# A change to a kernel

A Trainium2 kernel in Tile for eight cores. Each change is traced through the code before it is run; then its result is given, and at the end why.

## The inputs

From the reference program:

~~~python
kernel_name = 'mk_seq_preln_d1_jaxref_r4_cf9b87'
~~~

The reference program's inputs, by name, type and shape, before any split over the cores:

~~~text
L0_attn_input_tensor: bfloat16 [4, 1024, 256]
L0_attn_ln_gamma: bfloat16 [256]
L0_attn_ln_beta: bfloat16 [256]
L0_attn_W_in: bfloat16 [256, 1160]
L0_attn_b_in: bfloat16 [1160]
L0_attn_A_log: bfloat16 [8]
L0_attn_D_skip: bfloat16 [8]
L0_attn_dt_bias: bfloat16 [8]
L0_attn_W_out: bfloat16 [512, 256]
L0_attn_b_out: bfloat16 [256]
L0_ffn_Wr: bfloat16 [8, 256]
L0_ffn_br: bfloat16 [8]
L0_ffn_Wl1: bfloat16 [8, 256, 1024]
L0_ffn_bl1: bfloat16 [8, 1024]
L0_ffn_Wl2: bfloat16 [8, 512, 256]
L0_ffn_bl2: bfloat16 [8, 256]
L0_ffn_biases_N: bfloat16 [8]
~~~

## The kernel

This version passes the check below. Parts that the changes do not touch are left out, as marked.

~~~python
import concourse.bass as bass
from concourse import mybir
from concourse.libnrt import PhysicalAddress
from concourse.replica_groups import get_dma_mask_from_physical, logical_to_physical_core_id
F32 = mybir.dt.float32
BF = mybir.dt.bfloat16
ACT = mybir.ActivationFunctionType
OP = mybir.AluOpType
EPS = 1e-5
CAP = 64
NT = 4
ORDERED = {mybir.EngineType.PE, mybir.EngineType.Activation, mybir.EngineType.DVE, mybir.EngineType.Pool}
def input_shard_spec():
    return {"L0_attn_input_tensor": (("core_a", "core_b"), "hbm", None)}
def kernel(tc, ins, outs):
    nc = tc.nc
    V, S, G, PE = nc.vector, nc.scalar, nc.gpsimd, nc.tensor
    out = outs[0]
    x = ins["L0_attn_input_tensor"]
    W_in, W_out = ins["L0_attn_W_in"], ins["L0_attn_W_out"]
    Wl1, Wl2 = ins["L0_ffn_Wl1"], ins["L0_ffn_Wl2"]
    with (
        tc.sbuf_pool(name="const", bufs=1) as cp,
        tc.sbuf_pool(name="work", bufs=2) as wp,
        tc.psum_pool(name="ps", bufs=1) as pp,
    ):
        def ps_t():
            return pp.tile([128, 1024], BF, tag="pt", name="pt", bufs=2)
        def ps_m(shape=(128, 512)):
            return pp.tile(list(shape), F32, tag="mm", name="mm", bufs=6)
        x_sb = cp.tile([128, NT, 256], BF, name="x_sb")
# ... lines 32 to 34 left out
        w_in = cp.tile([128, 2, 1160], BF, name="w_in")
        w_inv = W_in[:, :].rearrange("(k p) n -> p k n", p=128)
        nc.scalar.dma_start(out=w_in[:, :, 512:1160], in_=w_inv[:, :, 512:1160])
        vec = cp.tile([4, 128], BF, name="vec")
        nc.sync.dma_start(out=vec[0:2, :], in_=ins["L0_attn_ln_gamma"][:].rearrange("(k p) -> k p", p=128))
        nc.sync.dma_start(out=vec[2:4, :], in_=ins["L0_attn_ln_beta"][:].rearrange("(k p) -> k p", p=128))
        srow = cp.tile([1, 32], BF, name="srow")
        nc.sync.dma_start(out=srow[:, 0:8], in_=ins["L0_attn_A_log"][:].unsqueeze(0))
        nc.sync.dma_start(out=srow[:, 8:16], in_=ins["L0_attn_D_skip"][:].unsqueeze(0))
        hp = cp.tile([128, 256], BF, name="hp")
        V.memset(hp[:], 0.0)
        ones = cp.tile([128, 512], BF, name="ones")
        V.memset(ones[:], 1.0)
        o128 = ones[:, 0:128]
        mhalf = cp.tile([128, 4], F32, name="mhalf")
        V.memset(mhalf[:], -0.5)
        one1 = cp.tile([128, 1], F32, name="one1")
        V.memset(one1[:], 0.0)
        brow = cp.tile([128, 1160], BF, name="brow")
        V.memset(brow[:], 0.0)
        nc.sync.dma_start(out=brow[0:1, :], in_=ins["L0_attn_b_in"][:].unsqueeze(0))
        nc.sync.dma_start(out=brow[1:2, 1152:1160], in_=ins["L0_attn_dt_bias"][:].unsqueeze(0))
        w_cc = cp.tile([128, 2, 128], BF, name="w_cc")
        b_cc = cp.tile([128, 128], BF, name="b_cc")
        V.memset(b_cc[:], 0.0)
        for g in range(2):
            nc.sync.dma_start(out=w_cc[:, :, g * 64 : (g + 1) * 64], in_=w_inv[:, :, 1088:1152])
            nc.sync.dma_start(out=b_cc[0:1, g * 64 : (g + 1) * 64], in_=ins["L0_attn_b_in"][1088:1152].unsqueeze(0))
        nc.sync.dma_start(out=w_in[:, :, 0:512], in_=w_inv[:, :, 0:512])
        w_out = cp.tile([128, 4, 256], BF, name="w_out")
        nc.sync.dma_start(out=w_out[:], in_=W_out[:, :].rearrange("(k p) n -> p k n", p=128))
        bl2 = cp.tile([8, 256], BF, name="bl2")
        nc.sync.dma_start(out=bl2[:], in_=ins["L0_ffn_bl2"][:, :])
        wl1 = cp.tile([128, 8, 2, 1024], BF, name="wl1")
        wl2 = cp.tile([128, 8, 4, 256], BF, name="wl2")
        def load_experts(q, part):
            if part & 1:
                nc.sync.dma_start(
                    out=wl1[:, 2 * q : 2 * q + 2, :, :],
                    in_=Wl1[2 * q : 2 * q + 2, :, :].rearrange("e (k p) n -> p e k n", p=128),
                )
            if part & 2:
                nc.sync.dma_start(
                    out=wl2[:, 2 * q : 2 * q + 2, :, :],
                    in_=Wl2[2 * q : 2 * q + 2, :, :].rearrange("e (k p) n -> p e k n", p=128),
                )
        vec2 = cp.tile([64, 128], BF, name="vec2")
        wr = cp.tile([8, 256], BF, name="wr")
        bo = cp.tile([128, 272], BF, name="bo")
# ... lines 84 to 91 left out
        ident = cp.tile([128, 128], BF, name="ident")
        triU = cp.tile([128, 128], BF, name="triU")
        triS = cp.tile([128, 128], BF, name="triS")
        m1 = cp.tile([128, 128], BF, name="m1")
        triX = cp.tile([128, 128, 8], BF, name="triX")
        iotaX = cp.tile([128, 64, 8], BF, name="iotaX")
        st = cp.tile([128, NT, 6], F32, name="st")
        mv = cp.tile([128, NT, 2], F32, name="mv")
        rv = cp.tile([128, NT], F32, name="rv")
        u = cp.tile([128, NT, 256], BF, name="u")
        nT = cp.tile([128, 2, 512], BF, name="nT")
        vcol = cp.tile([128, 4], F32, name="vcol")
        bc = cp.tile([128, 16], F32, name="bc")
        eA = cp.tile([128, 8], F32, name="eA")
        D_bc = cp.tile([128, 8], BF, name="D_bc")
        dmy = cp.tile([128, 1], F32, name="dmy")
        dt = cp.tile([128, NT, 8], F32, name="dt")
        a = cp.tile([128, NT, 8], BF, name="a")
        ecs = cp.tile([128, 152], F32, name="ecs")
        dtw = cp.tile([128, 2, NT, 8], F32, name="dtw")
        xwF = cp.tile([128, NT, 8, 64], BF, name="xwF")
        DI = cp.tile([128, 8, 128], BF, name="DI")
        xs = cp.tile([128, NT, 8, 64], BF, name="xs")
        xw = cp.tile([128, 3, 8, 64], BF, name="xw")
        dtx = cp.tile([128, NT, 8, 64], BF, name="dtx")
        Bt = cp.tile([128, NT, 64], BF, name="Bt")
        BT = cp.tile([64, 512], BF, name="BT")
        CT = cp.tile([128, 512], BF, name="CT")
        dec = cp.tile([128, NT, 4], F32, name="dec")
        pdec = cp.tile([128, NT, 4], F32, name="pdec")
        H = cp.tile([128, 3, 256], F32, name="H")
        hb = cp.tile([128, NT, 256], BF, name="hb")
        Fb = cp.tile([128, 256], BF, name="Fb")
        aU = cp.tile([128, NT, 128, 8], BF, name="aU")
        M = cp.tile([128, NT, 8, 128], BF, name="M")
        sz = cp.tile([128, NT, 512], BF, name="sz")
        r1 = cp.tile([128, NT], F32, name="r1")
        nm1 = cp.tile([128, NT], F32, name="nm1")
        base = cp.tile([128, NT, 256], F32, name="base")
        vcol2 = cp.tile([128, 64], F32, name="vcol2")
        wrT = cp.tile([128, 2, 16], BF, name="wrT")
        x1 = cp.tile([128, NT, 256], F32, name="x1")
        n2 = cp.tile([128, NT, 256], BF, name="n2")
        ga = [[cp.tile([128, 4, 512], BF, name=f"ga{hf}{j}") for j in range(2)] for hf in range(2)]
        def x2_of(c):
            return ga[c // 2][0][:, 0, c % 2 * 256 : c % 2 * 256 + 256]
        s2 = cp.tile([128, NT, 6], F32, name="s2")
        m2 = cp.tile([128, NT, 2], F32, name="m2")
        def spin(n, w=512):
            pw = ps_m()
            for _ in range(n):
                PE.matmul(pw[:, 0:w], lhsT=o128, rhs=ones[:, 0:w], start=True, stop=True)
        def spin_in(t, n):
            for _ in range(n):
                PE.matmul(t[:, 0:512], lhsT=o128, rhs=ones[:], start=True, stop=True)
        def tok(k, c):
            return nT[:, k, c * 128 : (c + 1) * 128]
        def proj(dst, c, lo, hi):
            PE.matmul(dst, lhsT=tok(0, c), rhs=w_in[:, 0, lo:hi], start=True, stop=False)
            PE.matmul(dst, lhsT=tok(1, c), rhs=w_in[:, 1, lo:hi], start=False, stop=False)
            PE.matmul(dst, lhsT=o128, rhs=brow[:, lo:hi], start=False, stop=True)
        def rows(t):
            return t.rearrange("p h d -> p (h d)")
        def route(logical, target):
            src, dst = logical_to_physical_core_id(logical), logical_to_physical_core_id(target)
            return PhysicalAddress.from_phys(dst), get_dma_mask_from_physical(src, dst)
# ... lines 158 to 161 left out
        ):
# ... lines 163 to 214 left out
            def x_proj(c):
                px[c] = ps_m()
                proj(px[c][:], c, 512, 1024)
# ... lines 218 to 241 left out
            S.activation(out=ecs[:], in_=pcs[:, 0:152], func=ACT.Exp)
            def ec(b, c):
                return ecs[:, 32 * b + 8 * c : 32 * b + 8 * c + 8]
            def a_tri(q, c):
                q.tensor_tensor(out=aU[:, c], in0=triX[:], in1=a[:, c, :].unsqueeze(1).to_broadcast([128, 128, 8]),
                                op=OP.mult)
# ... lines 248 to 251 left out
            def d_mats(c):
                Ls[c] = wp.tile([128, 8, 128], BF, name="L", bufs=4)
                for g in range(2):
                    pD = ps_m()
                    PE.matmul(pD[:], lhsT=m1[:], rhs=aU[:, c, 64 * g : 64 * g + 64, :].rearrange("p t h -> p (t h)"),
                              start=True, stop=True)
                    S.activation(out=Ls[c][:, :, 64 * g : 64 * g + 64], in_=pD[:].rearrange("p (t h) -> p h t", h=8),
                                 func=ACT.Exp)
# ... lines 260 to 265 left out
            def xw_final(c):
                V.tensor_tensor(out=xwF[:, c], in0=px[c][:].rearrange("p (h d) -> p h d", h=8),
                                in1=dtw[:, 0, c, :].unsqueeze(2).to_broadcast([128, 8, 64]), op=OP.mult)
            def xs_copy(c):
                S.copy(out=rows(xs[:, c]), in_=px[c][:])
            def xw_chunk(c):
                G.tensor_tensor(out=xw[:, c], in0=xs[:, c],
                                in1=dtw[:, 1, c, :].unsqueeze(2).to_broadcast([128, 8, 64]), op=OP.mult)
            def dtx_of(c):
                G.tensor_tensor(out=dtx[:, c], in0=xs[:, c],
                                in1=dt[:, c, :].unsqueeze(2).to_broadcast([128, 8, 64]), op=OP.mult)
# ... lines 277 to 286 left out
            for c in (1, 2, 3):
                for g in range(2):
                    ps = slice(64 * g, 64 * g + 64)
                    G.tensor_copy(out=pdec[ps, c], in_=ecs[ps, 120 + 8 * c + 4 * g : 124 + 8 * c + 4 * g])
            pF = ps_m()
            def final_state(c):
                for g in range(2):
                    PE.matmul(pF[64 * g : 64 * g + 64, 0:256], lhsT=Bt[:, c, :],
                              rhs=rows(xwF[:, c, 4 * g : 4 * g + 4, :]), start=(c == 0), stop=(c == 3))
            final_state(0)
            final_state(1)
            pB = ps_m()
            for k in range(2):
                PE.matmul(pB[0:64, :], lhsT=w_in[:, k, 1024:1088], rhs=nT[:, k, :], start=(k == 0), stop=False)
            PE.matmul(pB[0:64, :], lhsT=brow[:, 1024:1088], rhs=ones[:], start=False, stop=True)
            final_state(2)
            final_state(3)
            S.copy(out=Fb[:], in_=pF[:, 0:256])
            S.copy(out=BT[:], in_=pB[0:64, :])
            V.tensor_copy(out=dec[0:64], in_=ecs[0:64, 64:96].rearrange("p (c h) -> p c h", h=8)[:, :, 0:4])
            V.tensor_copy(out=dec[64:128], in_=ecs[64:128, 64:96].rearrange("p (c h) -> p c h", h=8)[:, :, 4:8])
            a_tri(V, 1)
            a_tri(V, 2)
            V.tensor_copy(out=wl1[0:1, 2:8:2, 0, 0:1], in_=Fb[0:1, 0:3].unsqueeze(2))
            V.tensor_copy(out=wl2[0:1, 0:8:2, 0, 0:1], in_=Fb[0:1, 0:4].unsqueeze(2))
            load_experts(0, 2)
            for q in (1, 2, 3):
                load_experts(q, 3)
            pC = ps_m()
            for k in range(2):
                PE.matmul(pC[:], lhsT=w_cc[:, k, :], rhs=nT[:, k, :], start=(k == 0), stop=False)
            PE.matmul(pC[:], lhsT=b_cc[:], rhs=ones[:], start=False, stop=True)
            S.copy(out=CT[:], in_=pC[:])
            Gms = {}
            def gram(c):
                cs = slice(c * 128, (c + 1) * 128)
                pG = ps_m()
                PE.matmul(pG[:, 0:128], lhsT=BT[:, cs], rhs=CT[0:64, cs], start=True, stop=True)
                Gms[c] = wp.tile([128, 128], BF, name="Gm", bufs=3)
                V.tensor_tensor(out=Gms[c][:], in0=pG[:, 0:128], in1=triU[:], op=OP.mult)
            def m_mul(q, c):
                q.tensor_tensor(out=M[:, c, :, :], in0=Ls[c][:],
                                in1=Gms[c][:].unsqueeze(1).to_broadcast([128, 8, 128]), op=OP.mult)
            def h4(t):
                return t.rearrange("p (h d) -> p h d", h=4)
            pSs = {}
            def state_mm(c):
                pSs[c] = ps_m()
                for g in range(2):
                    PE.matmul(pSs[c][64 * g : 64 * g + 64, 0:256], lhsT=Bt[:, c, :],
                              rhs=rows(xw[:, c, 4 * g : 4 * g + 4, :]), start=True, stop=True)
            def state(c):
                if c == 0:
                    V.tensor_copy(out=H[:, 0, :], in_=pSs[c][:, 0:256])
                else:
                    state_decay(V, c)
                    state_add(c)
            hds = {}
            def state_decay(q, c):
                hds[c] = wp.tile([128, 4, 64], F32, name="ht", bufs=5)
                q.tensor_tensor(out=hds[c][:], in0=h4(H[:, c - 1, :]),
                                in1=dec[:, c, :].unsqueeze(2).to_broadcast([128, 4, 64]), op=OP.mult)
            def state_add(c):
                V.tensor_tensor(out=H[:, c, :], in0=rows(hds[c][:]), in1=pSs[c][:, 0:256], op=OP.add)
            for arm in tc.SwitchCoreId([mybir.EngineType.Pool], n=128):
                if arm.logical % 2:
                    cc.wait_inc(cc.sems[4], route(arm.logical - 1, arm.logical)[1].bit_count(), acquire=[hp[:]])
                else:
                    pa, mask = route(arm.logical, arm.logical + 1)
                    cc.remote_dma(hp[:], Fb[:], remote_sem=cc.sems[4], pid=pa.pnc, routing_id=pa.rid,
                                  dma_engine_mask=mask)
            d_mats(1)
            xs_copy(3)
            state_mm(0)
            d_mats(2)
            gram(0)
            gram(1)
            d_mats(3)
            m_mul(V, 0)
            state(0)
            pz = {}
            def z_proj(c):
                pz[c] = ps_m()
                proj(pz[c][:], c, 0, 512)
            hts = {}
            def hp_decay(c):
                hts[c] = wp.tile([128, 4, 64], F32, name="ht", bufs=5)
                G.tensor_tensor(out=hts[c][:], in0=h4(hp[:]),
                                in1=pdec[:, c, :].unsqueeze(2).to_broadcast([128, 4, 64]), op=OP.mult)
            def make_hb(c, q=V):
                q.tensor_tensor(out=hb[:, c, :], in0=rows(hts[c][:]), in1=H[:, c - 1, :], op=OP.add)
            tis, py, ygs, yTs, pIs, pos_ = {}, {}, {}, {}, {}, {}
            def inter_mm(c):
                cs = slice(c * 128, (c + 1) * 128)
                pIs[c] = [ps_m(), ps_m()]
                for g in range(2):
                    ps = slice(64 * g, 64 * g + 64)
                    st_in = hb[ps, c, :] if c else hp[ps, :]
                    PE.matmul(pIs[c][g][:, 0:256], lhsT=CT[ps, cs], rhs=st_in, start=True, stop=True)
            def inter(c, groups=(0, 1)):
                if 0 in groups:
                    tis[c] = wp.tile([128, 8, 64], BF, name="ti", bufs=4)
                for g in groups:
                    V.tensor_tensor(out=tis[c][:, 4 * g : 4 * g + 4, :], in0=h4(pIs[c][g][:, 0:256]),
                                    in1=ec(0, c)[:, 4 * g : 4 * g + 4].unsqueeze(2).to_broadcast([128, 4, 64]),
                                    op=OP.mult)
            def skip_in(c):
                py[c] = ps_m()
                for h in range(8):
                    PE.matmul(py[c][:, h * 64 : (h + 1) * 64], lhsT=DI[:, h, :], rhs=xs[:, c, h, :], start=(h == 0),
                              stop=False)
            def y_in(c):
                if c not in py:
                    skip_in(c)
                for h in range(8):
                    PE.matmul(py[c][:, h * 64 : (h + 1) * 64], lhsT=M[:, c, h, :], rhs=dtx[:, c, h, :], start=False,
                              stop=False)
            def y_out(c):
                PE.matmul(py[c][:], lhsT=ident[:], rhs=rows(tis[c][:]), start=False, stop=True)
                ygs[c] = wp.tile([128, 512], BF, name="yg")
            def y_gate(c):
                V.tensor_tensor(out=ygs[c][:], in0=py[c][:], in1=sz[:, c, :], op=OP.mult)
            def t_stage(c):
                pt = ps_t()
                for k in range(4):
                    PE.transpose(pt[:, k * 128 : (k + 1) * 128], ygs[c][:, k * 128 : (k + 1) * 128], ident[:])
                yTs[c] = wp.tile([128, 4, 128], BF, name="yT")
                S.copy(out=yTs[c][:].rearrange("p k t -> p (k t)"), in_=pt[:, 0:512])
            def base_of(c):
                if c < 2:
                    S.activation(out=base[:, c, :], in_=x_sb[:, c, :], func=ACT.Identity, scale=r1[:, c : c + 1],
                                 bias=nm1[:, c : c + 1])
                else:
                    G.tensor_scalar(out=base[:, c, :], in0=x_sb[:, c, :], scalar1=r1[:, c : c + 1],
                                    scalar2=nm1[:, c : c + 1], op0=OP.mult, op1=OP.add)
            def z_gate(c):
                S.activation(out=sz[:, c, :], in_=pz[c][:], func=ACT.Silu)
            def o_stage(c):
                po = ps_m()
                for k in range(4):
                    PE.matmul(po[:, 0:256], lhsT=yTs[c][:, k, :], rhs=w_out[:, k, :], start=(k == 0), stop=False)
                PE.matmul(po[:, 0:256], lhsT=o128, rhs=bo[:, 0:256], start=False, stop=True)
                pos_[c] = po
            def x_stage(c):
                V.tensor_tensor(out=x1[:, c, :], in0=pos_[c][:, 0:256], in1=base[:, c, :], op=OP.add)
                V.bn_stats(out=s2[:, c, :], in_=x1[:, c, :])
            def aggr(c):
                V.bn_aggr(out=m2[:, c, :], in_=s2[:, c, :])
            rs = cp.tile([128, NT], F32, name="rs")
            n2T = cp.tile([128, NT, 2, 128], BF, name="n2T")
            mk = cp.tile([128, NT, 8], BF, name="mk")
            sc = cp.tile([128, NT, 8], F32, name="sc")
            pos = cp.tile([128, NT, 8], BF, name="pos")
            gw = cp.tile([128, NT, 8], BF, name="gw")
            P = cp.tile([128, NT, 64, 8], BF, name="P")
            PT = cp.tile([128, 2, 2, 8, 128], BF, name="PT")
            gT = cp.tile([8, 2, 2, 128], BF, name="gT")
            cnt = cp.tile([1, NT, 8], F32, name="cnt")
            top = cp.tile([1, 8], F32, name="top")
            over = cp.tile([1, 1], mybir.dt.int32, name="over")
            def r_stats(c):
                V.tensor_scalar(out=rs[:, c : c + 1], in0=m2[:, c, 1:2], scalar1=EPS, scalar2=None, op0=OP.add)
                G.tensor_tensor(out=rs[:, c : c + 1], in0=rs[:, c : c + 1], in1=mhalf[:, 0:1], op=OP.pow)
            def r_norm(c):
                V.tensor_scalar(out=n2[:, c, :], in0=x1[:, c, :], scalar1=m2[:, c, 0:1], scalar2=rs[:, c : c + 1],
                                op0=OP.subtract, op1=OP.mult)
            def r_trans(c, q=None):
                pt = ps_t()
                for k in range(2):
                    PE.transpose(pt[:, k * 128 : (k + 1) * 128], n2[:, c, k * 128 : (k + 1) * 128], ident[:])
                src = pt[:, 0:256].rearrange("p (k t) -> p k t", k=2)
                if q is S:
                    S.copy(out=n2T[:, c], in_=src)
                else:
                    V.tensor_copy(out=n2T[:, c], in_=src)
            def r_top(c):
                o = ps_m()[:, 0:16]
                PE.matmul(o, lhsT=o128, rhs=bo[:, 256:272], start=True, stop=False)
                for k in range(2):
                    PE.matmul(o, lhsT=n2T[:, c, k, :], rhs=wrT[:, k, :], start=False, stop=(k == 1))
                mx = wp.tile([128, 8], F32, name="mx")
                V.max(out=mx[:], in_=o[:, 8:16])
                V.tensor_tensor(out=mk[:, c, :], in0=o[:, 8:16], in1=mx[:, 1:2].to_broadcast([128, 8]), op=OP.is_ge)
                V.tensor_copy(out=sc[:, c, :], in_=o[:, 0:8])
            def r_rank(c):
                pk = ps_m()
                PE.matmul(pk[:, 0:8], lhsT=triS[:], rhs=mk[:, c, :], start=True, stop=True)
                PE.matmul(pk[:, 8:16], lhsT=o128, rhs=mk[:, c, :], start=True, stop=True)
                V.scalar_tensor_tensor(out=pos[:, c, :], in0=mk[:, c, :], scalar=-256.0, in1=pk[:, 0:8],
                                       op0=OP.mult, op1=OP.add)
                V.tensor_copy(out=cnt[:, c, :], in_=pk[0:1, 8:16])
            def count_over():
                V.max(out=top[:], in_=cnt[:].rearrange("p a b -> p (a b)"))
                V.tensor_scalar(out=over[:], in0=top[:, 0:1], scalar1=CAP + 0.5, scalar2=None, op0=OP.is_gt)
            def r_slots(c):
                V.tensor_tensor(out=P[:, c], in0=iotaX[:], in1=pos[:, c, :].unsqueeze(1).to_broadcast([128, 64, 8]),
                                op=OP.is_equal)
            def r_gates(c):
                ms = wp.tile([128, 8], F32, name="ms")
                sS = wp.tile([128, 1], F32, name="sS")
                th = wp.tile([128, 8], F32, name="th")
                V.scalar_tensor_tensor(out=ms[:], in0=sc[:, c, :], scalar=-0.5, in1=mk[:, c, :],
                                       op0=OP.mult, op1=OP.mult, accum_out=sS[:])
                S.activation(out=th[:], in_=sc[:, c, :], func=ACT.Tanh, bias=sS[:])
                V.tensor_scalar(out=th[:], in0=th[:], scalar1=0.5, scalar2=0.5, op0=OP.mult, op1=OP.add)
                V.tensor_tensor(out=gw[:, c, :], in0=th[:], in1=mk[:, c, :], op=OP.mult)
            def r_gather(c):
                hf, i = c // 2, c % 2
                if i == 0:
                    xgs[hf] = wp.tile([128, 8, 2, 2, 64], BF, name="xg")
                for k in range(2):
                    pg = pp.tile([128, 512], F32, tag="pt", name="pg", bufs=2) if hf else ps_m()
                    PE.matmul(pg[:], lhsT=n2[:, c, k * 128 : (k + 1) * 128], rhs=rows(P[:, c]), start=True, stop=True)
                    src = pg[:].rearrange("p (c e) -> p e c", e=8)
                    if k:
                        S.copy(out=xgs[hf][:, :, k, i, :], in_=src)
                    else:
                        V.tensor_copy(out=xgs[hf][:, :, k, i, :], in_=src)
            def r_pw(c):
                G.tensor_tensor(out=P[:, c], in0=P[:, c], in1=gw[:, c, :].unsqueeze(1).to_broadcast([128, 64, 8]),
                                op=OP.mult)
            def r_pt(hf):
                pt = ps_t()
                for i in range(2):
                    for e in range(8):
                        PE.transpose(pt[64 * i : 64 * i + 64, e * 128 : (e + 1) * 128], P[:, 2 * hf + i, :, e], ident[:])
                for i in range(2):
                    ps = slice(64 * i, 64 * i + 64)
                    S.copy(out=rows(PT[ps, hf, i]), in_=pt[ps, :])
            def r_gt(hf):
                pt = pp.tile([128, 1024], BF, tag="mm", name="gtp", bufs=6)
                for i in range(2):
                    PE.transpose(pt[0:8, i * 128 : (i + 1) * 128], gw[:, 2 * hf + i, :], ident[:])
                S.copy(out=gT[:, hf].rearrange("p i t -> p (i t)"), in_=pt[0:8, 0:256])
            ys, hTs, acc, xgs = {}, {}, {}, {}
            def up(hf, e):
                xe = xgs[hf][:, e].rearrange("p k i c -> p k (i c)")
                pa, pb = ps_m(), ps_m()
                for m in range(4):
                    for k in range(2):
                        PE.matmul(pa[:, m * 128 : (m + 1) * 128], lhsT=wl1[:, e, k, m * 128 : (m + 1) * 128],
                                  rhs=xe[:, k, :], start=(k == 0), stop=(k == 1))
                for m in range(4):
                    for k in range(2):
                        PE.matmul(pb[:, m * 128 : (m + 1) * 128],
                                  lhsT=wl1[:, e, k, 512 + m * 128 : 512 + (m + 1) * 128],
                                  rhs=xe[:, k, :], start=(k == 0), stop=(k == 1))
                hT = hTs[hf, e] = wp.tile([128, 4, 128], BF, name="hT")
                for m in range(4):
                    sa = wp.tile([128, 128], BF, name="sa", bufs=4)
                    j = e * 8 + m
                    S.activation(out=sa[:], in_=pa[:, m * 128 : (m + 1) * 128], func=ACT.Silu,
                                 bias=vcol2[:, j : j + 1])
                    V.scalar_tensor_tensor(out=hT[:, m, :], in0=pb[:, m * 128 : (m + 1) * 128],
                                           scalar=vcol2[:, j + 4 : j + 5], in1=sa[:], op0=OP.add, op1=OP.mult)
            def down(hf, e):
                p = pp.tile([128, 512], F32, tag="pt", name="pd", bufs=2)
                hT = hTs.pop((hf, e))
                for m in range(4):
                    PE.matmul(p[:, 0:256], lhsT=hT[:, m, :], rhs=wl2[:, e, m, :], start=(m == 0), stop=(m == 3))
                ys[hf, e] = wp.tile([128, 256], BF, name="ys", bufs=3)
                S.copy(out=ys[hf, e][:], in_=p[:, 0:256])
            def scat(hf, e):
                if e == 0:
                    acc[hf] = ps_m()
                    for i in range(2):
                        PE.matmul(acc[hf][:, i * 256 : i * 256 + 256], lhsT=gT[:, hf, i, :], rhs=bl2[:], start=(i == 0),
                                  stop=False)
                for i in range(2):
                    PE.matmul(acc[hf][:, i * 256 : i * 256 + 256], lhsT=PT[:, hf, i, e, :], rhs=ys[hf, e][:],
                              start=False, stop=(e == 7 and i == 1))
                if e == 7:
                    V.tensor_tensor(out=ga[hf][0][:, 0, :], in0=acc[hf][:],
                                    in1=x1[:, 2 * hf : 2 * hf + 2, :].rearrange("p c d -> p (c d)"), op=OP.add)
            def overflow():
                over_r = nc.values_load(over[:, :], min_val=0, max_val=1)
                with tc.If(over_r > 0):
                    iotaY = aU[:, 0, 0:64, :]
                    V.tensor_scalar(out=iotaY, in0=iotaX[:], scalar1=float(CAP), scalar2=None, op0=OP.add)
                    P2 = aU[:, 1].rearrange("p (i s) e -> p i s e", i=2)
                    xg2 = M[:, 0:2].rearrange("p a (z k) (i s) -> p (a z) k i s", k=2, i=2)
                    PT2 = M[:, 2]
                    hT2 = M[:, 3, 0:4, :]
                    sa2 = aU[:, 2, 0:64, :].rearrange("p t h -> p (t h)")
                    pt2 = aU[:, 2, 96:112, :].rearrange("p t h -> p (t h)")
                    ys2 = aU[:, 2, 64:96, :].rearrange("p t h -> p (t h)")
                    for hf in range(2):
                        dst = (lambda c: x1[:, c, :]) if hf else x2_of
                        for i in range(2):
                            c = 2 * hf + i
                            V.tensor_tensor(out=P2[:, i], in0=iotaY,
                                            in1=pos[:, c, :].unsqueeze(1).to_broadcast([128, 64, 8]),
                                            op=OP.is_equal)
                            for k in range(2):
                                pg = ps_m()
                                PE.matmul(pg[:], lhsT=n2[:, c, k * 128 : (k + 1) * 128], rhs=rows(P2[:, i]),
                                          start=True, stop=True)
                                V.tensor_copy(out=xg2[:, :, k, i, :], in_=pg[:].rearrange("p (c e) -> p e c", e=8))
                            V.tensor_tensor(out=P2[:, i], in0=P2[:, i],
                                            in1=gw[:, c, :].unsqueeze(1).to_broadcast([128, 64, 8]), op=OP.mult)
                        pt = ps_t()
                        for i in range(2):
                            for e in range(8):
                                PE.transpose(pt[64 * i : 64 * i + 64, e * 128 : (e + 1) * 128], P2[:, i, :, e], ident[:])
                        S.copy(out=PT2.rearrange("p e t -> p (e t)"), in_=pt[:])
                        with tc.For_i(0, 8, 1) as e:
                            pa, pb = ps_m(), ps_m()
                            for m in range(8):
                                for k in range(2):
                                    PE.matmul((pb if m > 3 else pa)[:, m % 4 * 128 : m % 4 * 128 + 128],
                                              lhsT=wl1[:, bass.ds(e, 1), k, m * 128 : (m + 1) * 128].rearrange("p a m -> p (a m)"),
                                              rhs=xg2[:, bass.ds(e, 1), k].rearrange("p a i s -> p (a i s)"),
                                              start=(k == 0), stop=(k == 1))
                            for m in range(4):
                                ms = slice(m * 128, (m + 1) * 128)
                                S.activation(out=sa2[:, ms], in_=pa[:, ms], func=ACT.Silu,
                                             bias=vcol2[:, bass.ds(e * 8 + m, 1)])
                                V.scalar_tensor_tensor(out=hT2[:, m, :], in0=pb[:, ms],
                                                       scalar=vcol2[:, bass.ds(e * 8 + m + 4, 1)],
                                                       in1=sa2[:, ms], op0=OP.add, op1=OP.mult)
                            p = ps_m()
                            for m in range(4):
                                PE.matmul(p[:, 0:256], lhsT=hT2[:, m, :],
                                          rhs=wl2[:, bass.ds(e, 1), m, :].rearrange("p a m -> p (a m)"), start=(m == 0),
                                          stop=(m == 3))
                            S.copy(out=ys2, in_=p[:, 0:256])
                            V.tensor_copy(out=pt2, in_=PT2[:, bass.ds(e, 1), :].rearrange("p a t -> p (a t)"))
                            for i in range(2):
                                ps = slice(64 * i, 64 * i + 64)
                                pa = ps_m()
                                PE.matmul(pa[:, 0:256], lhsT=pt2[ps, :],
                                          rhs=ys2[ps, :], start=True, stop=True)
                                V.tensor_tensor(out=dst(2 * hf + i), in0=pa[:, 0:256], in1=dst(2 * hf + i),
                                                op=OP.add)
            ov = out[:, :, :].rearrange("b s d -> (b s) d").rearrange("(r c p) d -> p r c d", r=8, p=128)
            def send(hf):
                for arm in tc.SwitchCoreId([mybir.EngineType.Pool, mybir.EngineType.SP], n=128):
                    r = arm.logical % 8
                    first = arm.logical - r
                    if r == 0:
                        for j in range(2):
                            n = sum(route(first + k, first)[1].bit_count() for k in range(max(4 * j, 1), 4 * j + 4))
                            cc.wait_inc(cc.sems[2 * hf + j], n, acquire=[ga[hf][j][:]])
                        for j in range(2):
                            gv = ga[hf][j][:].rearrange("p r (c d) -> p r c d", c=2)
                            for i in range(2):
                                nc.sync.dma_start(out=ov[:, 4 * j : 4 * j + 4, 2 * hf + i], in_=gv[:, :, i])
                    else:
                        pa, mask = route(arm.logical, first)
                        cc.remote_dma(ga[hf][r // 4][:, r % 4, :], ga[hf][0][:, 0, :], remote_sem=cc.sems[2 * hf + r // 4],
                                      pid=pa.pnc, routing_id=pa.rid, dma_engine_mask=mask)
            hp_decay(1)
            dtx_of(1)
            make_hb(1)
            m_mul(V, 1)
            inter_mm(0)
            y_in(0)
            z_proj(0)
            inter(0)
            inter_mm(1)
            xw_chunk(1)
            hp_decay(2)
            hp_decay(3)
            z_proj(1)
            y_in(1)
            inter(1)
            y_out(0)
            z_gate(0)
            z_gate(1)
            base_of(0)
            y_out(1)
            xw_chunk(2)
            dtx_of(2)
            y_gate(0)
            y_gate(1)
            state_mm(1)
            t_stage(0)
            z_proj(2)
            t_stage(1)
            base_of(1)
            o_stage(0)
            gram(2)
            m_mul(V, 2)
            x_stage(0)
            o_stage(1)
            z_gate(2)
            aggr(0)
            r_stats(0)
            x_stage(1)
            aggr(1)
            r_stats(1)
            pt = ps_t()
            PE.transpose(pt[:, 0:64], vec2[:, :], ident[0:64, 0:64])
            for k in range(2):
                PE.transpose(pt[:, 64 + k * 8 : 72 + k * 8], wr[:, k * 128 : (k + 1) * 128], ident[0:8, 0:8])
            z_proj(3)
            z_gate(3)
            dtx_of(3)
            base_of(2)
            base_of(3)
            state_decay(V, 1)
            r_norm(0)
            state_add(1)
            r_norm(1)
            V.tensor_copy(out=vcol2[:], in_=pt[:, 0:64])
            V.tensor_copy(out=wrT[:].rearrange("p k (b e) -> p k b e", b=2),
                          in_=pt[:, 64:80].rearrange("p (k e) -> p k e", k=2).unsqueeze(2).to_broadcast([128, 2, 2, 8]))
            r_trans(0, S)
            r_trans(1)
            gram(3)
            r_top(0)
            state_mm(2)
            r_top(1)
            r_rank(0)
            r_rank(1)
            make_hb(2)
            r_slots(0)
            r_slots(1)
            r_gather(0)
            r_gather(1)
            up(0, 0)
            m_mul(G, 3)
            r_gates(0)
            r_gates(1)
            r_pw(0)
            r_pw(1)
            state(2)
            make_hb(3)
            steps = [(hf, e) for hf in range(2) for e in range(8)]
            hooks = {0: lambda: (inter_mm(2), y_in(2), inter(2), y_out(2), y_gate(2), r_gt(0)),
                     1: lambda: (r_pt(0), inter_mm(3), y_in(3), inter(3), y_out(3), t_stage(2), y_gate(3)),
                     2: lambda: (o_stage(2), t_stage(3), x_stage(2), aggr(2), r_stats(2)),
                     3: lambda: (o_stage(3), r_norm(2), x_stage(3), aggr(3), r_stats(3)),
                     4: lambda: (r_trans(2), r_norm(3)),
                     5: lambda: (r_top(2), r_trans(3, S)),
                     6: lambda: (r_rank(2), r_top(3), r_slots(2)),
                     7: lambda: (r_rank(3), r_slots(3), r_gather(2), count_over(), r_gather(3), r_gates(2), r_gates(3), r_pw(2), r_pw(3)),
                     8: lambda: r_gt(1),
                     9: lambda: r_pt(1)}
            G.memset(PT[64:128, :, 0].rearrange("p h e t -> p h (e t)"), 0.0)
            G.memset(PT[0:64, :, 1].rearrange("p h e t -> p h (e t)"), 0.0)
            for n in range(18):
                if 0 < n < 16:
                    up(*steps[n])
                if n in hooks:
                    hooks[n]()
                if 1 <= n < 17:
                    down(*steps[n - 1])
                if n >= 2:
                    scat(*steps[n - 2])
                if n == 9:
                    overflow()
                    send(0)
            send(1)
~~~

## The check

Each version is built for the chip and then run in the instruction-level simulator with its race detector on. The run must end, and the outputs must be finite and agree with the reference within bounds. A version can fail by a data race, a semaphore race, a deadlock, NaN or inf, wrong values, a read of memory that it has not written, or a refusal by the build. The simulator fills memory that was never written with NaN and refuses most reads of bytes that still belong to an earlier tile. Tile gives a tile its slot at its first write; tiles of one tag take their slots in the order in which the code first writes them, while other ready work may be reordered; a deadlock over slots is found when the kernel is built.

## Change 1, to the kernel above

~~~diff
--- before.py
+++ after.py
@@ -43,6 +43,8 @@
         nc.sync.dma_start(out=srow[:, 8:16], in_=ins["L0_attn_D_skip"][:].unsqueeze(0))
         hp = cp.tile([128, 256], BF, name="hp")
         V.memset(hp[:], 0.0)
+        PT = cp.tile([128, 2, 2, 8, 128], BF, name="PT")
+        G.memset(PT[64:128, :, 0].rearrange("p h e t -> p h (e t)"), 0.0)
         ones = cp.tile([128, 512], BF, name="ones")
         V.memset(ones[:], 1.0)
         o128 = ones[:, 0:128]
@@ -317,16 +319,25 @@
                 PE.matmul(pC[:], lhsT=w_cc[:, k, :], rhs=nT[:, k, :], start=(k == 0), stop=False)
             PE.matmul(pC[:], lhsT=b_cc[:], rhs=ones[:], start=False, stop=True)
             S.copy(out=CT[:], in_=pC[:])
+            pz = {}
+            def z_proj(c):
+                pz[c] = ps_m()
+                proj(pz[c][:], c, 0, 512)
             Gms = {}
-            def gram(c):
-                cs = slice(c * 128, (c + 1) * 128)
+            def gram2(c):
                 pG = ps_m()
-                PE.matmul(pG[:, 0:128], lhsT=BT[:, cs], rhs=CT[0:64, cs], start=True, stop=True)
-                Gms[c] = wp.tile([128, 128], BF, name="Gm", bufs=3)
-                V.tensor_tensor(out=Gms[c][:], in0=pG[:, 0:128], in1=triU[:], op=OP.mult)
+                for j in range(2):
+                    cs = slice((c + j) * 128, (c + j + 1) * 128)
+                    PE.matmul(pG[:, j * 128 : j * 128 + 128], lhsT=BT[:, cs], rhs=CT[0:64, cs], start=(j == 0),
+                              stop=(j == 1))
+                g2 = wp.tile([128, 2, 128], BF, name="Gm")
+                V.tensor_tensor(out=g2[:], in0=pG[:, 0:256].rearrange("p (j t) -> p j t", j=2),
+                                in1=triU[:].unsqueeze(1).to_broadcast([128, 2, 128]), op=OP.mult)
+                for j in range(2):
+                    Gms[c + j] = g2[:, j, :]
             def m_mul(q, c):
                 q.tensor_tensor(out=M[:, c, :, :], in0=Ls[c][:],
-                                in1=Gms[c][:].unsqueeze(1).to_broadcast([128, 8, 128]), op=OP.mult)
+                                in1=Gms[c].unsqueeze(1).to_broadcast([128, 8, 128]), op=OP.mult)
             def h4(t):
                 return t.rearrange("p (h d) -> p h d", h=4)
             pSs = {}
@@ -356,18 +367,13 @@
                     cc.remote_dma(hp[:], Fb[:], remote_sem=cc.sems[4], pid=pa.pnc, routing_id=pa.rid,
                                   dma_engine_mask=mask)
             d_mats(1)
-            xs_copy(3)
             state_mm(0)
             d_mats(2)
-            gram(0)
-            gram(1)
+            gram2(0)
+            z_proj(0)
             d_mats(3)
             m_mul(V, 0)
             state(0)
-            pz = {}
-            def z_proj(c):
-                pz[c] = ps_m()
-                proj(pz[c][:], c, 0, 512)
             hts = {}
             def hp_decay(c):
                 hts[c] = wp.tile([128, 4, 64], F32, name="ht", bufs=5)
@@ -378,18 +384,16 @@
             tis, py, ygs, yTs, pIs, pos_ = {}, {}, {}, {}, {}, {}
             def inter_mm(c):
                 cs = slice(c * 128, (c + 1) * 128)
-                pIs[c] = [ps_m(), ps_m()]
+                pIs[c] = ps_m()
                 for g in range(2):
                     ps = slice(64 * g, 64 * g + 64)
                     st_in = hb[ps, c, :] if c else hp[ps, :]
-                    PE.matmul(pIs[c][g][:, 0:256], lhsT=CT[ps, cs], rhs=st_in, start=True, stop=True)
-            def inter(c, groups=(0, 1)):
-                if 0 in groups:
-                    tis[c] = wp.tile([128, 8, 64], BF, name="ti", bufs=4)
-                for g in groups:
-                    V.tensor_tensor(out=tis[c][:, 4 * g : 4 * g + 4, :], in0=h4(pIs[c][g][:, 0:256]),
-                                    in1=ec(0, c)[:, 4 * g : 4 * g + 4].unsqueeze(2).to_broadcast([128, 4, 64]),
-                                    op=OP.mult)
+                    PE.matmul(pIs[c][:, g * 256 : g * 256 + 256], lhsT=CT[ps, cs], rhs=st_in, start=(g == 0),
+                              stop=(g == 1))
+            def inter(c):
+                tis[c] = wp.tile([128, 8, 64], BF, name="ti", bufs=4)
+                V.tensor_tensor(out=tis[c][:], in0=pIs[c][:].rearrange("p (h d) -> p h d", h=8),
+                                in1=ec(0, c).unsqueeze(2).to_broadcast([128, 8, 64]), op=OP.mult)
             def skip_in(c):
                 py[c] = ps_m()
                 for h in range(8):
@@ -427,8 +431,9 @@
                     PE.matmul(po[:, 0:256], lhsT=yTs[c][:, k, :], rhs=w_out[:, k, :], start=(k == 0), stop=False)
                 PE.matmul(po[:, 0:256], lhsT=o128, rhs=bo[:, 0:256], start=False, stop=True)
                 pos_[c] = po
-            def x_stage(c):
+            def x_add(c):
                 V.tensor_tensor(out=x1[:, c, :], in0=pos_[c][:, 0:256], in1=base[:, c, :], op=OP.add)
+            def bn(c):
                 V.bn_stats(out=s2[:, c, :], in_=x1[:, c, :])
             def aggr(c):
                 V.bn_aggr(out=m2[:, c, :], in_=s2[:, c, :])
@@ -439,9 +444,8 @@
             pos = cp.tile([128, NT, 8], BF, name="pos")
             gw = cp.tile([128, NT, 8], BF, name="gw")
             P = cp.tile([128, NT, 64, 8], BF, name="P")
-            PT = cp.tile([128, 2, 2, 8, 128], BF, name="PT")
             gT = cp.tile([8, 2, 2, 128], BF, name="gT")
-            cnt = cp.tile([1, NT, 8], F32, name="cnt")
+            cnt = cp.tile([1, 32], F32, name="cnt")
             top = cp.tile([1, 8], F32, name="top")
             over = cp.tile([1, 1], mybir.dt.int32, name="over")
             def r_stats(c):
@@ -471,23 +475,30 @@
             def r_rank(c):
                 pk = ps_m()
                 PE.matmul(pk[:, 0:8], lhsT=triS[:], rhs=mk[:, c, :], start=True, stop=True)
-                PE.matmul(pk[:, 8:16], lhsT=o128, rhs=mk[:, c, :], start=True, stop=True)
                 V.scalar_tensor_tensor(out=pos[:, c, :], in0=mk[:, c, :], scalar=-256.0, in1=pk[:, 0:8],
                                        op0=OP.mult, op1=OP.add)
-                V.tensor_copy(out=cnt[:, c, :], in_=pk[0:1, 8:16])
-            def count_over():
-                V.max(out=top[:], in_=cnt[:].rearrange("p a b -> p (a b)"))
+            def counts(hf):
+                pk = ps_m()
+                PE.matmul(pk[:, 0:16], lhsT=o128, rhs=mk[:, 2 * hf : 2 * hf + 2, :].rearrange("p c e -> p (c e)"),
+                          start=True, stop=True)
+                V.tensor_copy(out=cnt[:, 16 * hf : 16 * hf + 16], in_=pk[0:1, 0:16])
+                if hf == 0:
+                    return
+                V.max(out=top[:], in_=cnt[:])
                 V.tensor_scalar(out=over[:], in0=top[:, 0:1], scalar1=CAP + 0.5, scalar2=None, op0=OP.is_gt)
             def r_slots(c):
                 V.tensor_tensor(out=P[:, c], in0=iotaX[:], in1=pos[:, c, :].unsqueeze(1).to_broadcast([128, 64, 8]),
                                 op=OP.is_equal)
-            def r_gates(c):
+            ths = {}
+            def gates_in(c):
                 ms = wp.tile([128, 8], F32, name="ms")
                 sS = wp.tile([128, 1], F32, name="sS")
-                th = wp.tile([128, 8], F32, name="th")
+                ths[c] = wp.tile([128, 8], F32, name="th")
                 V.scalar_tensor_tensor(out=ms[:], in0=sc[:, c, :], scalar=-0.5, in1=mk[:, c, :],
                                        op0=OP.mult, op1=OP.mult, accum_out=sS[:])
-                S.activation(out=th[:], in_=sc[:, c, :], func=ACT.Tanh, bias=sS[:])
+                S.activation(out=ths[c][:], in_=sc[:, c, :], func=ACT.Tanh, bias=sS[:])
+            def gates_out(c):
+                th = ths[c]
                 V.tensor_scalar(out=th[:], in0=th[:], scalar1=0.5, scalar2=0.5, op0=OP.mult, op1=OP.add)
                 V.tensor_tensor(out=gw[:, c, :], in0=th[:], in1=mk[:, c, :], op=OP.mult)
             def r_gather(c):
@@ -495,7 +506,7 @@
                 if i == 0:
                     xgs[hf] = wp.tile([128, 8, 2, 2, 64], BF, name="xg")
                 for k in range(2):
-                    pg = pp.tile([128, 512], F32, tag="pt", name="pg", bufs=2) if hf else ps_m()
+                    pg = pp.tile([128, 512], F32, tag="pt", name="pg", bufs=2)
                     PE.matmul(pg[:], lhsT=n2[:, c, k * 128 : (k + 1) * 128], rhs=rows(P[:, c]), start=True, stop=True)
                     src = pg[:].rearrange("p (c e) -> p e c", e=8)
                     if k:
@@ -505,14 +516,13 @@
             def r_pw(c):
                 G.tensor_tensor(out=P[:, c], in0=P[:, c], in1=gw[:, c, :].unsqueeze(1).to_broadcast([128, 64, 8]),
                                 op=OP.mult)
-            def r_pt(hf):
+            def r_pt(c):
+                hf, i = c // 2, c % 2
+                ps = slice(64 * i, 64 * i + 64)
                 pt = ps_t()
-                for i in range(2):
-                    for e in range(8):
-                        PE.transpose(pt[64 * i : 64 * i + 64, e * 128 : (e + 1) * 128], P[:, 2 * hf + i, :, e], ident[:])
-                for i in range(2):
-                    ps = slice(64 * i, 64 * i + 64)
-                    S.copy(out=rows(PT[ps, hf, i]), in_=pt[ps, :])
+                for e in range(8):
+                    PE.transpose(pt[ps, e * 128 : (e + 1) * 128], P[:, c, :, e], ident[:])
+                S.copy(out=rows(PT[ps, hf, i]), in_=pt[ps, :])
             def r_gt(hf):
                 pt = pp.tile([128, 1024], BF, tag="mm", name="gtp", bufs=6)
                 for i in range(2):
@@ -641,100 +651,112 @@
             m_mul(V, 1)
             inter_mm(0)
             y_in(0)
-            z_proj(0)
+            z_proj(1)
             inter(0)
             inter_mm(1)
             xw_chunk(1)
             hp_decay(2)
             hp_decay(3)
-            z_proj(1)
+            y_out(0)
             y_in(1)
             inter(1)
-            y_out(0)
             z_gate(0)
             z_gate(1)
+            gram2(2)
+            y_out(1)
+            xs_copy(3)
             base_of(0)
-            y_out(1)
             xw_chunk(2)
             dtx_of(2)
             y_gate(0)
             y_gate(1)
             state_mm(1)
             t_stage(0)
-            z_proj(2)
+            m_mul(V, 2)
             t_stage(1)
             base_of(1)
             o_stage(0)
-            gram(2)
-            m_mul(V, 2)
-            x_stage(0)
+            dtx_of(3)
+            base_of(2)
+            base_of(3)
+            G.memset(PT[0:64, :, 1].rearrange("p h e t -> p h (e t)"), 0.0)
+            x_add(0)
             o_stage(1)
-            z_gate(2)
-            aggr(0)
-            r_stats(0)
-            x_stage(1)
-            aggr(1)
-            r_stats(1)
             pt = ps_t()
             PE.transpose(pt[:, 0:64], vec2[:, :], ident[0:64, 0:64])
             for k in range(2):
                 PE.transpose(pt[:, 64 + k * 8 : 72 + k * 8], wr[:, k * 128 : (k + 1) * 128], ident[0:8, 0:8])
+            bn(0)
+            x_add(1)
+            aggr(0)
+            r_stats(0)
+            bn(1)
+            aggr(1)
+            r_stats(1)
+            z_proj(2)
+            z_gate(2)
             z_proj(3)
             z_gate(3)
-            dtx_of(3)
-            base_of(2)
-            base_of(3)
+            r_norm(0)
             state_decay(V, 1)
-            r_norm(0)
+            r_norm(1)
+            r_trans(0, S)
             state_add(1)
-            r_norm(1)
+            state_mm(2)
+            r_trans(1)
             V.tensor_copy(out=vcol2[:], in_=pt[:, 0:64])
             V.tensor_copy(out=wrT[:].rearrange("p k (b e) -> p k b e", b=2),
                           in_=pt[:, 64:80].rearrange("p (k e) -> p k e", k=2).unsqueeze(2).to_broadcast([128, 2, 2, 8]))
-            r_trans(0, S)
-            r_trans(1)
-            gram(3)
             r_top(0)
-            state_mm(2)
+            spin(1)
             r_top(1)
             r_rank(0)
+            r_slots(0)
+            spin(1)
             r_rank(1)
+            r_gather(0)
+            r_slots(1)
+            r_gather(1)
+            gates_in(0)
+            gates_in(1)
+            up(0, 0)
             make_hb(2)
-            r_slots(0)
-            r_slots(1)
-            r_gather(0)
-            r_gather(1)
-            up(0, 0)
-            m_mul(G, 3)
-            r_gates(0)
-            r_gates(1)
+            gates_out(0)
+            gates_out(1)
             r_pw(0)
             r_pw(1)
-            state(2)
-            make_hb(3)
+            m_mul(G, 3)
+            counts(0)
             steps = [(hf, e) for hf in range(2) for e in range(8)]
-            hooks = {0: lambda: (inter_mm(2), y_in(2), inter(2), y_out(2), y_gate(2), r_gt(0)),
-                     1: lambda: (r_pt(0), inter_mm(3), y_in(3), inter(3), y_out(3), t_stage(2), y_gate(3)),
-                     2: lambda: (o_stage(2), t_stage(3), x_stage(2), aggr(2), r_stats(2)),
-                     3: lambda: (o_stage(3), r_norm(2), x_stage(3), aggr(3), r_stats(3)),
-                     4: lambda: (r_trans(2), r_norm(3)),
-                     5: lambda: (r_top(2), r_trans(3, S)),
-                     6: lambda: (r_rank(2), r_top(3), r_slots(2)),
-                     7: lambda: (r_rank(3), r_slots(3), r_gather(2), count_over(), r_gather(3), r_gates(2), r_gates(3), r_pw(2), r_pw(3)),
-                     8: lambda: r_gt(1),
-                     9: lambda: r_pt(1)}
-            G.memset(PT[64:128, :, 0].rearrange("p h e t -> p h (e t)"), 0.0)
-            G.memset(PT[0:64, :, 1].rearrange("p h e t -> p h (e t)"), 0.0)
+            hooks = {(0, 0): lambda: (inter_mm(2), y_in(2), inter(2)),
+                     (1, 0): lambda: (y_out(2), state(2), make_hb(3), r_pt(0), y_gate(2)),
+                     (1, 1): lambda: r_pt(1),
+                     (2, 0): lambda: (t_stage(2), inter_mm(3), y_in(3), inter(3), r_gt(0)),
+                     (2, 1): lambda: (o_stage(2), x_add(2), bn(2), aggr(2), r_stats(2)),
+                     (3, 0): lambda: (y_out(3), y_gate(3), r_norm(2)),
+                     (3, 1): lambda: (t_stage(3), r_trans(2)),
+                     (4, 0): lambda: (o_stage(3), r_top(2), x_add(3), bn(3), aggr(3), r_stats(3)),
+                     (4, 1): lambda: (r_rank(2), r_slots(2)),
+                     (5, 0): lambda: r_norm(3),
+                     (5, 1): lambda: (r_trans(3), r_gather(2)),
+                     (6, 0): lambda: r_top(3),
+                     (6, 1): lambda: (r_rank(3), r_slots(3), counts(1)),
+                     (7, 0): lambda: (r_gather(3), gates_in(2), gates_in(3)),
+                     (8, 0): lambda: (gates_out(2), gates_out(3), r_pw(2), r_pw(3)),
+                     (9, 0): lambda: (r_gt(1), r_pt(2)),
+                     (9, 1): lambda: r_pt(3)}
             for n in range(18):
                 if 0 < n < 16:
                     up(*steps[n])
-                if n in hooks:
-                    hooks[n]()
+                if (n, 0) in hooks:
+                    hooks[n, 0]()
                 if 1 <= n < 17:
                     down(*steps[n - 1])
                 if n >= 2:
                     scat(*steps[n - 2])
-                if n == 9:
+                if (n, 1) in hooks:
+                    hooks[n, 1]()
+                if n == 10:
                     overflow()
                     send(0)
             send(1)
~~~

### Trace

1. The diff, in order:
- `PT` is created early, with `G.memset(PT[64:128, :, 0]...)`.
- `z_proj` and `pz` move up (tag `mm`).
- `gram` becomes `gram2`: one `mm` tile at columns 0:128 and 128:256, with `Gm` now [128, 2, 128] and default bufs 2.
- `m_mul` reads `Gms[c]` as an access pattern.
- `xs_copy(3)` moves later, and `z_proj(0)` comes before `d_mats(3)`.
- `inter_mm` uses one `mm` tile instead of two, at columns 0:256 and 256:512. `inter` becomes one op over 512 columns.
- `x_stage` splits into `x_add` and `bn`.
- `cnt` becomes [1, 32], and `counts(hf)` replaces `count_over`.
- `r_gates` splits into `gates_in` and `gates_out`.
- `r_gather` takes tag `pt` for both halves.
- `r_pt` works per chunk.
- The main order and the hooks are rewritten, and `overflow` and `send(0)` move to n == 10.

2. `PT`. The early memset writes partitions 64:128 at i = 0. The other, `G.memset(PT[0:64, :, 1]...)`, stands before `x_add(0)`. `r_pt(c)` fills `PT[ps, hf, i]` on the complementary partitions. `r_pt(0)` runs at (1,0) and `r_pt(1)` at (1,1), while the first `scat(0, 0)` is at n = 2. `r_pt(2)` runs at (9,0) and `r_pt(3)` at (9,1), while `scat(1, 0)` is at n = 10. `gT` is written at (2,0) and (9,0), each before its `scat`. Every byte of `PT` has a writer before its reader.

3. `gram2`. Does the second matmul, with `start=False`, add onto stale data? For j = 0, `start` clears the bits of the whole bank. For j = 1 the columns 128:256 then have clear bits, so the matmul overwrites. Both take `BT[:, cs]` and `CT[0:64, cs]`, partitions 0 to 63, so both use the same row tile. `triU[:].unsqueeze(1).to_broadcast([128, 2, 128])` matches the [128, 2, 128] view. Two calls meet two `Gm` slots. `m_mul(G, 3)` reads SBUF only, which is legal for GpSimd.

4. `inter_mm`. The new lines are `pIs[c] = ps_m()` and, for g in 0 and 1, `PE.matmul(pIs[c][:, g * 256 : g * 256 + 256], lhsT=CT[ps, cs], rhs=st_in, start=(g == 0), stop=(g == 1))`, with `ps = slice(64 * g, 64 * g + 64)`.
For c = 0, g = 0 both operands lie on partitions 0:64, so the row tile starts at 0 and the output covers columns 0:256. For g = 1 both lie on partitions 64:128, so the row tile starts at 64 and the output covers columns 256:512. The tile is 128 x 512 fp32, which is 2 KiB, exactly one bank. The output partitions are 0:128 in both cases, so all four quadrants are shared.
On values, g = 0 clears the bits and g = 1 overwrites its own columns, so the arithmetic is sound.

5. Does anything order the two writes of step 4? The two matmuls are adjacent on PE and use disjoint rows of the array. The Trainium skill's TensorE page says matmuls on different row groups run concurrently, starting about 4 ns apart. A 256-column stream takes far longer than that. The skill's PSUM page says that different row tiles may not access one bank at the same time, that software must synchronise them, and that two such writes to one bank and quadrant raise `PSUM_COLLISION`. It adds that disjoint columns still collide. Between two TensorE instructions Tile supplies queue order only, which does not separate row tiles. No line puts a wait or a drain between g = 0 and g = 1.
The earlier code had `pIs[c] = [ps_m(), ps_m()]`, one bank per row tile, so this pair is new. It recurs for c = 1, 2 and 3, with `hb[ps, c, :]` as the moving operand. The suspicion stands: a PSUM bank conflict.

6. Could the build stop first on slots? Tag `mm` has 6. At `y_in(1)`, in code order, the live tiles are `px[3]`, `pz[0]`, `pz[1]`, `py[0]`, `pIs[1]` and `py[1]`, which makes six. `pG` of `gram2(2)` then needs one. `inter(1)` frees `pIs[1]`. `xs_copy(3)`, `z_gate(0)` and `z_gate(1)` need only finished projections as input. None waits on `pG`.
Later `state_mm(2)` holds one tile until `state(2)` at (1,0). `up` holds two, `pIs[2]` one and `py[2]` one, which makes five. At n = 2 to 4 there are at times, among others, `acc[0]`, `py[3]`, one `po` and two of `up`. No cycle appears.

7. Tag `pt` has 2 slots. The `vec2` tile stays live until the `wrT` copy, which is written after `r_trans(1)`. `r_trans(0)` takes the other slot and `S.copy` frees it, so `r_trans(1)` has a slot. The `vcol2` and `wrT` copies take their data only from the transposes. `r_gather` tiles are freed by their own copies, as are those of `down` and `r_pt`.

8. Routing order. `r_norm(2)` at (3,0) follows `r_stats(2)` at (2,1). Then come `r_trans(2)` (3,1), `r_top(2)` (4,0), `r_slots(2)` (4,1) and `r_gather(2)` (5,1). `r_norm(3)` is at (5,0), `r_top(3)` at (6,0) and `r_gather(3)` at (7,0), before `up(1, 0)` at n = 8. `counts(0)` and `counts(1)` fill `cnt` 0:16 and 16:32 before `V.max`. Gates for chunks 2 and 3 close at (8,0), before `r_gt(1)`. `th` has two slots and two live tiles. `overflow` at n = 10 follows `scat(0, 7)` at n = 9, the writer of `ga[0][0]`, and precedes `send(0)`.

9. State order. `state(2)` and `make_hb(3)` at (1,0) come before `inter_mm(3)` at (2,0). `make_hb(2)` comes before `inter_mm(2)` at (0,0). `ht` sees five tiles for five slots. `xs_copy(3)` precedes `dtx_of(3)`.

10. Weighing. Values, slots and first writes close. What remains is step 5, the two row tiles writing one bank, on each of four calls and on any schedule that keeps the pair adjacent. The build has no evident reason to refuse it, so the forecast is that the race detector reports a PSUM bank conflict, first at `inter_mm(0)`.

Verdict before the run: it fails with a data race (chance of passing: 7 in 100).

### Result

The version deadlocked.

~~~text
concourse.bass_interp.DeadlockException: Deadlock detected!
Tile mm_1434 (needed by I-1431, BassTileConditionalBlock from kernel.py::573) is waiting for a slot of tag 'mm' (without tag= or offset=, a tile's tag is its name) of pool 'ps' (bufs=6); only 1 of that tag's slots is held (by mm_1412), but this control-flow block can't start until as many are free as its body uses.
If the tiles on a line above must be live at the same time, raise bufs= for their tag or give some of them another tag.
Core 0, ins I-1603, BassTileSwitchBlock from kernel.py::633 deadlocked waiting for instruction I-1517, InstTensorTensor from kernel.py::629 to complete in instruction I-1603
Core 0, ins I-1603, BassTileSwitchBlock from kernel.py::633 deadlocked waiting for instruction I-1514, InstTensorTensor from kernel.py::629 to complete in instruction I-1603
Core 0, ins I-1603, BassTileSwitchBlock from kernel.py::633 deadlocked waiting for instruction I-1431, BassTileConditionalBlock from kernel.py::573 to start in instruction I-1603
Core 0, ins I-1814, InstMatmult from kernel.py::537 deadlocked waiting for instruction I-1531, InstMatmult from kernel.py::592 to start in instruction I-1814
Core 0, ins I-1814, InstMatmult from kernel.py::537 deadlocked waiting for instruction I-1601, InstMatmult from kernel.py::627 to start in instruction I-1814
Core 0, ins I-1814, InstMatmult from kernel.py::537 deadlocked waiting for instruction I-1431, BassTileConditionalBlock from kernel.py::573 to start in instruction I-1814
Core 0, ins I-1815, InstMatmult from kernel.py::537 deadlocked waiting for instruction I-1531, InstMatmult from kernel.py::592 to start in instruction I-1815
Core 0, ins I-1815, InstMatmult from kernel.py::537 deadlocked waiting for instruction I-1601, InstMatmult from kernel.py::627 to start in instruction I-1815
Core 0, ins I-1815, InstMatmult from kernel.py::537 deadlocked waiting for instruction I-1814, InstMatmult from kernel.py::537 to start in instruction I-1815
[cut]
~~~

## Trying a fix

The message says that the conditional block of `overflow()` (I-1431) cannot start, because its body needs all 6 slots of tag `mm` and `mm_1412` holds one. The change moved the call from `if n == 9:` to `if n == 10:`. At n == 10, `steps[n - 2]` is (1, 0), so `scat(1, 0)` has already opened `acc[1]` with `ps_m()`. That tile is last read by the add at `e == 7`, in n == 17, behind the block. Matmuls of `up` (I-1814, I-1815) also wait for the block, so `acc[1]` cannot finish first. The message is cut, but its root is printed. The repair places the block where no `mm` tile spans it: after `scat(0, 7)` closes `acc[0]` and before `scat(1, 0)`, which is the end of n == 9. `send(0)` needs no tile of its own.

~~~diff
--- before.py
+++ after.py
@@ -757,5 +757,5 @@
                 if (n, 1) in hooks:
                     hooks[n, 1]()
-                if n == 10:
+                if n == 9:
                     overflow()
                     send(0)
~~~

At the end of n == 9 `acc[0]` has been read, both `up` tiles have readers written earlier, and `acc[1]` is unopened, so all six slots can come free. The `pt` tiles of `down(1, 0)`, `r_pt(2)` and `r_pt(3)` end in their copies. `pos`, `gw` and `cnt` are complete. The build stopped before any run, so step 5 is untested: `inter_mm` still writes one bank from two row tiles, which the detector may report. That is the main risk. Chance of passing: 57 in 100.

The patched version failed with a data race.

~~~text
concourse.bass_interp.WorkerRaceCondition: Worker process crashed during simulation: 1 (exit code 1), 2 (exit code 1), 5 (exit code 1), 7 (exit code 1), 8 (exit code 1)
Worker 1 raised bass_rust.PsumBankConflict: PSUM bank conflict (core 0): PE WRITE(mm_566) and the earlier PE WRITE(mm_566) both use PSUM bank 3, partitions 0-31, and nothing orders them: the earlier instruction is PE instruction #190 and engine PE is only synchronized with PE instructions through #178. PSUM collision: two Tensor Engine matmuls from different row tiles (stationary operands at SBUF partitions 0 and 64, tiling mode 64x128) write the same PSUM bank quadrant (partitions 0-127 and 0-127) without ordering. The PE array runs different row tiles of one tiling mode concurrently; on trn2 [cut]
[cut]
~~~

### A second try, on top of the first

The first fault is gone: the build finishes and the conflict of step 5, hidden behind the slot deadlock, now shows. The message names `mm_566`, bank 3, with stationary operands at SBUF partitions 0 and 64, on core 0; its end is cut. That fits `inter_mm`: g = 0 takes `CT[0:64, cs]` and g = 1 takes `CT[64:128, cs]`, while `pIs[c] = ps_m()` gives both one bank and both write output partitions 0 to 127. Queue order does not separate row tiles. The repair gives each row tile its own bank, so the pair of tiles returns and `inter` reads each with its own op. The other merged tile, in `gram2`, takes both operands from partitions 0 to 63, so it can stay, as can the rest of the new order.

~~~diff
--- before.py
+++ after.py
@@ -385,14 +385,15 @@
             def inter_mm(c):
                 cs = slice(c * 128, (c + 1) * 128)
-                pIs[c] = ps_m()
+                pIs[c] = [ps_m(), ps_m()]
                 for g in range(2):
                     ps = slice(64 * g, 64 * g + 64)
                     st_in = hb[ps, c, :] if c else hp[ps, :]
-                    PE.matmul(pIs[c][:, g * 256 : g * 256 + 256], lhsT=CT[ps, cs], rhs=st_in, start=(g == 0),
-                              stop=(g == 1))
+                    PE.matmul(pIs[c][g][:, 0:256], lhsT=CT[ps, cs], rhs=st_in, start=True, stop=True)
             def inter(c):
                 tis[c] = wp.tile([128, 8, 64], BF, name="ti", bufs=4)
-                V.tensor_tensor(out=tis[c][:], in0=pIs[c][:].rearrange("p (h d) -> p h d", h=8),
-                                in1=ec(0, c).unsqueeze(2).to_broadcast([128, 8, 64]), op=OP.mult)
+                for g in range(2):
+                    V.tensor_tensor(out=tis[c][:, 4 * g : 4 * g + 4, :], in0=h4(pIs[c][g][:, 0:256]),
+                                    in1=ec(0, c)[:, 4 * g : 4 * g + 4].unsqueeze(2).to_broadcast([128, 4, 64]),
+                                    op=OP.mult)
             def skip_in(c):
                 py[c] = ps_m()
~~~

Two live tiles never share a bank, so the row tiles no longer meet. The risk is one more `mm` slot. At `inter_mm(1)` the live tiles are `px[3]`, `pz[0]`, `py[0]`, `pz[1]` and the pair, which makes six; `inter(1)` can free the pair before `py[1]`. At `inter_mm(2)`, `pSs[2]`, the pair and `py[2]` make four, beside the two of `up`. The release of a pair by `inter` needs no later `mm` tile. Faults behind this one remain possible, but none is evident. Chance of passing: 85 in 100.

The patched version passed the check.

The run confirms that the build finds slots for the two `pIs[c]` tiles and that the check passes with both patches; the patched version was not run on a chip. It does not test the second patch without the first. The faults are cured, not silenced. Given up are the one-tile `inter_mm`, the single op of `inter`, and the later place of `overflow()` and `send(0)`. The first try named the end of n == 9 as the place for the block, but it is not the only one: inside n == 10, before the call of `scat`, `acc[1]` is unopened as well. That place was not run.

## Why change 1 failed

Two rules decide. The first message gives one: for a tag whose tiles its body opens itself, like `mm` here, a control-flow block can't start until as many slots are free as its body uses. One pass of its `hf` loop calls `ps_m()` nine times, for a tag with six slots, so no `mm` tile may stay open across it. `if n == 9:` kept the block between `acc[0]` and `acc[1]`.

The other is in the Trainium skill's PSUM page: different row tiles may not write one bank at the same time, and software must order them. `pIs[c] = [ps_m(), ps_m()]` had kept them apart.

On a chip. The build stops while the instructions are being ordered, so no program exists and nothing reaches a chip.

The trace in hindsight. Step 8 stood at the spot: "`overflow` at n = 10 follows `scat(0, 7)` at n = 9". It checked only that `ga[0][0]` was written before the block and sent after it, and passed over `scat(1, 0)` at n = 10 itself. Step 6 counted `mm` only up to n = 4 and ended with "No cycle appears". No step counted `mm` slots at the conditional block. Step 10 then held that "Values, slots and first writes close", which was false for the slots, and assumed "The build has no evident reason to refuse it".

The rule that the block waits for all its slots comes from the message. Given that rule, the printed code shows the fault.

Steps 4 and 5 were right about the second fault, and the run after the first try confirmed it: two row tiles, one bank, no order between them. The deadlock only came earlier, at the build.

To carry over. When a change moves a `tc.If` body past a loop trip, list the tiles of its pool tags that are still open there, and check that the block can get all the slots its body uses without work that comes after it.
